# A change to a kernel

A Trainium2 kernel in raw Bass. Each change is traced through the code before it is run; then its result is given, and at the end why.

## The inputs

The reference program's inputs, by name, type and shape:

~~~text
x: float32 [3125, 256]
src: int32 [53125]
dst: int32 [53125]
L0_gnn_ln1_w: float32 [256]
L0_gnn_ln1_b: float32 [256]
L0_gnn_ln2_w: float32 [256]
L0_gnn_ln2_b: float32 [256]
L0_gnn_wq: float32 [256, 256]
L0_gnn_bq: float32 [256]
L0_gnn_wk: float32 [256, 256]
L0_gnn_bk: float32 [256]
L0_gnn_wv: float32 [256, 256]
L0_gnn_bv: float32 [256]
L0_gnn_wskip: float32 [256, 256]
L0_gnn_bskip: float32 [256]
L0_gnn_w1: float32 [256, 512]
L0_gnn_b1: float32 [512]
L0_gnn_w2: float32 [512, 256]
L0_gnn_b2: float32 [256]
L0_ffn_Wr: float32 [256, 8]
L0_ffn_br: float32 [8]
L0_ffn_W1: float32 [8, 256, 512]
L0_ffn_b1: float32 [8, 512]
L0_ffn_W2: float32 [8, 512, 256]
L0_ffn_b2: float32 [8, 256]
L0_ffn_gamma: float32 [256]
L0_ffn_beta: float32 [256]
L1_gnn_W1: float32 [256, 256]
L1_gnn_b1: float32 [256]
L1_gnn_W2: float32 [256, 256]
L1_gnn_b2: float32 [256]
L1_gnn_a: float32 [1]
L1_ffn_Wr: float32 [256, 8]
L1_ffn_br: float32 [8]
L1_ffn_ln_g: float32 [8, 256]
L1_ffn_ln_b: float32 [8, 256]
L1_ffn_W1: float32 [8, 256, 1024]
L1_ffn_b1: float32 [8, 1024]
L1_ffn_W2: float32 [8, 1024, 256]
L1_ffn_b2: float32 [8, 256]
~~~

## The kernel

This version passes the check below. Parts that the changes do not touch are left out, as marked.

~~~python
from contextlib import ExitStack
import math
import concourse.bass as bass
from concourse import mybir
F32 = mybir.dt.float32
F16 = mybir.dt.float16
BF16 = mybir.dt.bfloat16
I32 = mybir.dt.int32
ALU = mybir.AluOpType
ACT = mybir.ActivationFunctionType
AX = mybir.AxisListType.X
P = 128
N = 3125
D = 256
KD = D // P
E = 53125
HEADS = 4
C = D // HEADS
NT = (N + P - 1) // P
TAIL = N - (NT - 1) * P
EC = (E + P - 1) // P
RING = 8
ET = ((E + NT * (P - 1)) // P + RING) // RING * RING
EXPERTS = 8
EPS = 1e-5
FAR = 1e30
# ... lines 27 to 32 stand in the diff
def at(i, n=1):
    return bass.ds(i, n)
def flat(ap):
    return ap.rearrange("p o d -> p (o d)")
class Scope:
    def __init__(self, nc, ctx, tag):
        self.nc, self.ctx, self.tag = nc, ctx, tag
        self.sems = []
# ... lines 41 to 45 left out
    def sb(self, name, shape, dt=F32):
        return self.ctx.enter_context(self.nc.sbuf_tensor(f"{name}_{self.tag}", shape, dt))
    def ps(self, name, shape, dt=F32):
        return self.ctx.enter_context(self.nc.psum_tensor(f"{name}_{self.tag}", shape, dt))
    def sem(self, name):
        self.sems.append(self.nc.alloc_semaphore(f"{name}_{self.tag}"))
        return self.sems[-1]
def chained(dve, sem):
    step = [0]
    def then(ins):
        step[0] += 1
        ins.then_inc(sem, 1)
        dve.wait_ge(sem, step[0])
    return then
def row(dram, n=D):
    return dram.rearrange("(o d) -> o d", o=1).to_broadcast([P, n])
def constants(nc, sc):
# ... lines 63 to 65 left out
         "real": sc.sb("real", [P, P]), "ident": sc.sb("ident", [P, P]), "ident_b": sc.sb("ident_b", [P, P], BF16),
         "ones_b": sc.sb("ones_b", [P, P], BF16)}
    with ExitStack() as inner:
        filled = Scope(nc, inner, "const").sem("filled")
        block = inner.enter_context(nc.Block())
        @block.gpsimd
        def _(pool):
# ... lines 73 to 77 left out
            nc.gpsimd.memset(c["ones"][:, :], 1.0).then_inc(filled, 1)
# ... lines 79 to 87 left out
def load_nodes(nc, x, X):
    with ExitStack() as ctx:
        sc = Scope(nc, ctx, "load")
        cleared, loaded = sc.sem("cleared"), sc.sem("loaded")
        block = ctx.enter_context(nc.Block())
        @block.vector
        def _(dve):
            nc.vector.memset(X[:, NT - 1, :], 0.0).then_inc(cleared, 1)
        @block.sync
        def _(sp):
            sp.dma_start(X[:, 0:NT - 1, :], x[0:(NT - 1) * P, :].rearrange("(b p) d -> p b d", p=P)).then_inc(loaded, 16)
# ... lines 99 to 114 stand in the diff
        oth_i = sc.sb("oth_i", [P, EC], I32)
        tmp_i = sc.sb("tmp_i", [P, EC], I32)
        bucket_f = sc.sb("bucket_f", [P, EC])
        pay = sc.sb("pay", [P, 3, EC])
        member = sc.sb("member", [P, NT, EC])
        running = sc.sb("running", [P, NT, EC])
        zero = sc.sb("zero", [P, 1])
        count = sc.sb("count", [P, NT])
        upto = sc.sb("upto", [P, NT])
        ti = sc.sb("ti", [P, NT], I32)
        tf = sc.sb("tf", [P, NT])
        first = sc.sb("first", [P, NT])
        offset = sc.sb("offset", [P, NT])
        pos_f = sc.sb("pos_f", [P, EC])
        tile_f = sc.sb("tile_f", [P, EC])
        lane_f = sc.sb("lane_f", [P, EC])
        bfl = sc.sb("bfl", [1, ETX])
# ... lines 132 to 137 stand in the diff
        ps = [sc.ps(f"sorted{k}", [P, 512]) for k in range(3)]
        ps_before = sc.ps("before", [P, NT])
        ps_total = sc.ps("total", [P, NT])
# ... lines 141 to 146 stand in the diff
        def _(sp):
            sp.wait_ge(padded, 2)
            for dram, tile in ((key, key_i), (other, oth_i)):
# ... lines 150 to 155 stand in the diff
            nc.vector.memset(key_i[:, :], NT * P).then_inc(padded, 1)
            nc.vector.memset(oth_i[:, :], 0).then_inc(padded, 1)
            nc.vector.memset(zero[:, :], 0.0)
            nc.vector.memset(other_of[:, ET:ETX], 0)
            nc.vector.memset(local_of[:, ET:ETX], -1.0)
            nc.vector.memset(bucket_of[:, :], 0)
            nc.vector.memset(zl[:, :], 0.0)
            then(nc.vector.memset(zr[:, :], 0.0))
            dve.wait_ge(loaded, 64)
            then(nc.vector.tensor_scalar(tmp_i[:, :], key_i[:, :], 7, None, ALU.arith_shift_right))
# ... lines 166 to 179 left out
            nc.vector.tensor_tensor(count[:, 1:NT], upto[:, 1:NT], upto[:, 0:NT - 1], ALU.subtract).then_inc(counted, 1)
            dve.wait_ge(summed, 1)
# ... lines 182 to 201 left out
                then(nc.vector.tensor_tensor(begun, consts["iota_tf"][0:1, h * half:(h + 1) * half, None].to_broadcast([1, half, NT]),
                                             first[0:1, None, :].to_broadcast([1, half, NT]), ALU.is_ge))
                then(nc.vector.tensor_reduce(bfl[:, h * half:(h + 1) * half], begun, AX, ALU.add))
            then(nc.vector.tensor_scalar(bucket_of[:, LEAD:LEAD + ETX], bfl[:, :], -1.0, None, ALU.add))
            nc.vector.sem_inc(onehots_used, 2)
            with dve.Fori(0, EC // 2) as i:
                for u in range(2):
                    j = i * 2 + u
                    dve.wait_ge(onehots_used, j + 1)
                    nc.vector.tensor_scalar(in_tile[:, u, :], consts["iota_t"][:, :], tile_f[:, at(j)], None,
                                            ALU.is_equal).then_inc(onehots, 1)
                    for k in range(3):
                        nc.vector.tensor_scalar(in_lane[:, u, k, :], consts["iota_l"][:, :], lane_f[:, at(j)],
                                                pay[:, k, at(j)], ALU.is_equal, ALU.mult).then_inc(onehots, 1)
# ... lines 216 to 223 left out
            nc.tensor.matmul(ps_before[:, :], consts["below"][:, :], count[:, :], start=True, stop=True)
            nc.tensor.matmul(ps_total[:, :], consts["ones"][:, :], count[:, :], start=True, stop=True).then_inc(summed, 1)
# ... lines 226 to 234 left out
def layer_norm(nc, tag, src, dst, gamma=None, beta=None, add_to=None):
    with ExitStack() as ctx:
        sc = Scope(nc, ctx, tag)
# ... lines 238 to 243 left out
        loaded, chain, deviated = sc.sem("loaded"), sc.sem("chain"), sc.sem("deviated")
        stats_done, aggregated, scaled = sc.sem("stats_done"), sc.sem("aggregated"), sc.sem("scaled")
        block = ctx.enter_context(nc.Block())
        @block.sync
        def _(sp):
            if gamma is not None:
                sp.dma_start(g_row[:, :], row(gamma)).then_inc(loaded, 16)
                sp.dma_start(b_row[:, :], row(beta)).then_inc(loaded, 16)
        @block.scalar
        def _(act):
            act.wait_ge(aggregated, NT + 1)
            nc.scalar.activation(rstd[:, :], moments[:, :, 1], ACT.Sqrt, bias=eps[:, 0:1]).then_inc(deviated, 1)
# ... lines 256 to 284 left out
        sc = Scope(nc, ctx, tag)
        r = sc.sb("r", [P, D])
        loaded, chain = sc.sem("loaded"), sc.sem("chain")
        block = ctx.enter_context(nc.Block())
        @block.sync
        def _(sp):
            if row_dram is not None:
                sp.dma_start(r[:, :], row(row_dram)).then_inc(loaded, 16)
        @block.vector
        def _(dve):
            if row_dram is not None:
                dve.wait_ge(loaded, 16)
            work(r, chained(dve, chain))
# ... lines 298 to 302 left out
        sc = Scope(nc, ctx, tag)
# ... lines 304 to 307 left out
        ps_turn = [sc.ps(f"turn{u}", [P, D]) for u in range(2)]
        out = [sc.ps(f"out{u}", [P, max(width, 512) if width > 256 else width]) for u in range(2)]
        loaded, stored = sc.sem("loaded"), sc.sem("stored")
        pool_placed, pe_turned, act_turned = sc.sem("pool_placed"), sc.sem("pe_turned"), sc.sem("act_turned")
        pe_projected, dve_handled = sc.sem("pe_projected"), sc.sem("dve_handled")
        block = ctx.enter_context(nc.Block())
        @block.sync
        def _(sp):
            for dram, c0 in weights:
                sp.dma_start(W[:, :, c0:c0 + dram.shape[1]], dram.rearrange("(k p) n -> p k n", p=P)).then_inc(loaded, 16)
            for dram, c0 in bias_rows:
                sp.dma_start(biases[:, c0:c0 + dram.shape[0]], row(dram, dram.shape[0])).then_inc(loaded, 16)
            if stores:
                sp.wait_ge(dve_handled, (NT + 2) * steps)
                for table, buf in stores:
                    sp.dma_start(table.rearrange("(b p) d -> p b d", p=P), buf[:, :, :]).then_inc(stored, 16)
                sp.wait_ge(stored, 16 * len(stores))
        @block.gpsimd
        def _(pool):
            def body(t0, n):
                for u in range(n):
                    pool.wait_ge(pe_turned, t0 * 2 + (u + 1) * 2)
                    nc.gpsimd.tensor_copy(placed[:, u, :], flat(source[:, at(t0 + u), :])).then_inc(pool_placed, 1)
            in_pairs(pool, body)
# ... lines 332 to 354 left out
        def _(act):
            nc.scalar.sem_inc(act_turned, 2)
            def body(t0, n):
                for u in range(n):
                    act.wait_ge(pe_turned, t0 * 2 + (u + 3) * 2)
                    act.wait_ge(pe_projected, t0 + (u + 1))
                    nc.scalar.activation(turned[:, u, :], ps_turn[u][:, :], ACT.Copy).then_inc(act_turned, 1)
            in_pairs(act, body)
# ... lines 363 to 369 left out
                    def then(ins):
                        made[0] += 1
                        ins.then_inc(dve_handled, 1)
# ... lines 373 to 378 left out
        sc = Scope(nc, ctx, tag)
        placed = sc.sb("placed", [P, 2, D])
        ps_turn = [sc.ps(f"turn{u}", [P, D]) for u in range(2)]
        pool_placed, pe_turned, act_turned = sc.sem("pool_placed"), sc.sem("pe_turned"), sc.sem("act_turned")
        block = ctx.enter_context(nc.Block())
        @block.gpsimd
        def _(pool):
            def body(t0, n):
                for u in range(n):
                    pool.wait_ge(pe_turned, t0 * 2 + (u + 1) * 2)
                    nc.gpsimd.tensor_copy(placed[:, u, :], flat(source[:, at(t0 + u), :])).then_inc(pool_placed, 1)
            in_pairs(pool, body)
        @block.tensor
        def _(pe):
            nc.tensor.sem_inc(pe_turned, 4)
            def body(t0, n):
                for u in range(n):
                    pe.wait_ge(pool_placed, t0 + (u + 1))
                    pe.wait_ge(act_turned, t0 + (u + 1))
                    for k in range(KD):
                        nc.tensor.transpose(ps_turn[u][:, k * P:(k + 1) * P], placed[:, u, k * P:(k + 1) * P],
                                            consts["ident"][:, :]).then_inc(pe_turned, 1)
            in_pairs(pe, body)
        @block.scalar
        def _(act):
            nc.scalar.sem_inc(act_turned, 2)
            def body(t0, n):
                for u in range(n):
                    act.wait_ge(pe_turned, t0 * 2 + (u + 3) * 2)
                    nc.scalar.activation(dest[:, :, at((t0 + u) * P, P)], ps_turn[u][:, :].rearrange("p (k n) -> p k n", k=KD),
                                         ACT.Copy).then_inc(act_turned, 1)
            in_pairs(act, body)
# ... lines 411 to 414 left out
SLOTS = 4
LEAD = 4
# ... lines 417 to 422 left out
def done(eng, sem, i, s, lag=0):
# ... lines 424 to 435 left out
    shape = [P, n, P]
# ... lines 437 to 439 left out
    local_of, other_of, bucket_of = edges
    with ExitStack() as ctx:
        sc = Scope(nc, ctx, "score")
        rows = sc.sb("rows", [P, RING, D])
# ... lines 444 to 451 left out
        ps_turn = [sc.ps(f"turn{u}", [P, STEP * P]) for u in range(2)]
        ps_q = [sc.ps(f"q{u}", [P, STEP * D]) for u in range(2)]
        ps_all = [sc.ps(f"all{u}", [P, STEP, HEADS * P]) for u in range(2)]
        gathered = [sc.sem(f"gathered{r}") for r in range(RING)]
        indexed, begun, cleared = sc.sem("indexed"), sc.sem("begun"), sc.sem("cleared")
        dve_onehot, pe_turned, act_turned, act_away = (sc.sem(s) for s in ("dve_onehot", "pe_turned", "act_turned", "act_away"))
# ... lines 458 to 460 left out
        block = ctx.enter_context(nc.Block())
        @block.gpsimd
        def _(pool):
            gather_rows(nc, pool, k_table, rows, index, indexed, begun, gathered)
# ... lines 465 to 470 left out
            def turn(i, s):
                u, v = s % 2, s % SLOTS
                done(act, pe_turned, i, s)
                done(act, pe_q, i, s, SLOTS)
                nc.scalar.activation(turned[:, v, :, :].rearrange("p g e -> p (g e)"), ps_turn[u][:, :],
                                     ACT.Copy).then_inc(act_turned, 1)
                done(act, pe_all, i, s, SLOTS)
                nc.scalar.activation(away[:, v, :, :].rearrange("p g e -> p (g e)"), ps_turn[u][:, :], ACT.Copy, bias=-FAR,
                                     scale=FAR).then_inc(act_away, 1)
# ... lines 480 to 493 left out
            def turn(i, s):
                u = s % 2
                done(pe, dve_onehot, i, s)
                done(pe, act_away, i, s, 2)
                for g in range(STEP):
                    tr = nc.tensor.transpose(ps_turn[u][:, g * P:(g + 1) * P], onehot[:, u, g, :], consts["ident"][:, :])
                tr.then_inc(pe_turned, 1)
# ... lines 501 to 609 left out
    local_of, other_of, bucket_of = edges
    with ExitStack() as ctx:
        sc = Scope(nc, ctx, "attend")
        rows = sc.sb("rows", [P, RING, D])
# ... lines 614 to 618 left out
        ps_turn = [sc.ps(f"turn{u}", [P, BANK]) for u in range(2)]
        ps_most = [sc.ps(f"most{u}", [P, BANK]) for u in range(2)]
        ps_sum = [[sc.ps(f"sum{u}{g}", [P, BANK]) for g in range(STEP)] for u in range(2)]
        gathered = [sc.sem(f"gathered{r}") for r in range(RING)]
        indexed, begun, cleared, each_added = sc.sem("indexed"), sc.sem("begun"), sc.sem("cleared"), sc.sem("each_added")
        dve_onehot, pe_turned, act_turned, pe_most = (sc.sem(s) for s in ("dve_onehot", "pe_turned", "act_turned", "pe_most"))
        dve_less, act_exp, dve_message, pe_summed = (sc.sem(s) for s in ("dve_less", "act_exp", "dve_message", "pe_summed"))
        block = ctx.enter_context(nc.Block())
        @block.gpsimd
        def _(pool):
            gather_rows(nc, pool, v_table, rows, index, indexed, begun, gathered)
# ... lines 630 to 635 left out
            def turn(i, s):
                u = s % 2
                done(act, pe_turned, i, s)
                done(act, pe_most, i, s, 2)
                nc.scalar.activation(turned[:, u, :, :].rearrange("p g e -> p (g e)"), ps_turn[u][:, 0:STEP * P],
                                     ACT.Copy).then_inc(act_turned, 1)
# ... lines 642 to 660 left out
            def turn(i, s):
                u = s % 2
                done(pe, dve_onehot, i, s)
                done(pe, act_turned, i, s, 2)
                for g in range(STEP):
                    tr = nc.tensor.transpose(ps_turn[u][:, g * P:(g + 1) * P], onehot[:, s % SLOTS, g, :],
                                             consts["ident"][:, :])
                tr.then_inc(pe_turned, 1)
# ... lines 669 to 749 left out
    cur = flat(total[:, at(buckets[LEAD + s * STEP + g]), 0:width])
# ... lines 751 to 753 left out
    local_of, other_of, bucket_of = edges
    with ExitStack() as ctx:
        sc = Scope(nc, ctx, tag)
        rows = sc.sb("rows", [P, RING, D + 1])
# ... lines 758 to 760 left out
        gathered = [sc.sem(f"gathered{r}") for r in range(RING)]
        indexed, begun, cleared, each_added = sc.sem("indexed"), sc.sem("begun"), sc.sem("cleared"), sc.sem("each_added")
        dve_onehot, pe_summed = sc.sem("dve_onehot"), sc.sem("pe_summed")
        block = ctx.enter_context(nc.Block())
        @block.gpsimd
        def _(pool):
            gather_rows(nc, pool, table, rows, index, indexed, begun, gathered)
        @block.scalar
        def _(act):
            for s in range(STEPS):
                copy_index(nc, index, other_of, s * STEP, s, indexed)
            with act.Fori(0, ET // RING) as i:
                for s in range(STEPS):
                    done(act, pe_summed, i, s)
                    copy_index(nc, index, other_of, i * RING + (s * STEP + RING), s, indexed)
# ... lines 776 to 809 left out
        sc = Scope(nc, ctx, "join")
        none = sc.sb("none", [P, NT, HEADS])
        chain = sc.sem("chain")
        block = ctx.enter_context(nc.Block())
# ... lines 814 to 825 left out
def divide_by_count(nc, tag, total, table=None, bias=None, slope=None, residual=None, dest=None, add_to=None):
    with ExitStack() as ctx:
        sc = Scope(nc, ctx, tag)
# ... lines 829 to 833 left out
        loaded, chain, divided, stored = sc.sem("loaded"), sc.sem("chain"), sc.sem("divided"), sc.sem("stored")
        block = ctx.enter_context(nc.Block())
        @block.sync
        def _(sp):
            if table is not None:
                sp.wait_ge(divided, 1)
                sp.dma_start(table.rearrange("(b p) d -> p b d", p=P), total[:, :, 0:D]).then_inc(stored, 16)
                sp.wait_ge(stored, 16)
            else:
                sp.dma_start(b_row[:, :], row(bias)).then_inc(loaded, 16)
                sp.dma_start(a[:, :], row(slope, 1)).then_inc(loaded, 16)
# ... lines 845 to 870 left out
    found = []
# ... lines 872 to 874 left out
        first = sc[f"first{n}"]
        one = sc[f"one{n}"]
        wide = [P, T, EXPERTS]
# ... lines 878 to 896 left out
def softmax_steps(nc, dve, then, peak, sums, x, T, exp_asked, exp_done, n):
    shape = [P, T, x.shape[2]]
    then(nc.vector.tensor_reduce(peak[:, :], x[:, :, :], AX, ALU.max))
    nc.vector.tensor_tensor(x[:, :, :], x[:, :, :], peak[:, :, None].to_broadcast(shape), ALU.subtract).then_inc(exp_asked, 1)
# ... lines 901 to 904 left out
def route_all(nc, consts, U, Wr, br, chosen, gate):
    capacity = float(math.ceil(N * 1.25 / EXPERTS))
    with ExitStack() as ctx:
        sc = Scope(nc, ctx, "route")
        wr = sc.sb("wr", [P, D, EXPERTS])
        wide = sc.sb("wide", [P, D, EXPERTS])
# ... lines 911 to 914 left out
        over = sc.sb("over", [P, 1, EXPERTS])
        two = sc.sb("two", [P, 1, 2])
        peak, sums = sc.sb("peak", [P, 1]), sc.sb("sums", [P, 1])
        tops = top_buffers(sc, 1)
        total = sc.ps("total", [P, D])
        loaded, chain, summed = sc.sem("loaded"), sc.sem("chain"), sc.sem("summed")
        exp_asked, exp_done = sc.sem("exp_asked"), sc.sem("exp_done")
        block = ctx.enter_context(nc.Block())
        @block.sync
        def _(sp):
            sp.dma_start(wr[:, :, :].rearrange("p d e -> p (d e)"), row(Wr.rearrange("d e -> (d e)"), D * EXPERTS)).then_inc(loaded, 16)
            sp.dma_start(br_row[:, 0, :], row(br, EXPERTS)).then_inc(loaded, 16)
        @block.tensor
        def _(pe):
            nc.tensor.matmul(total[:, :], consts["real"][:, :], U[:, NT - 1, :], start=True, stop=False)
            for t in range(NT - 1):
                mm = nc.tensor.matmul(total[:, :], consts["ones"][:, :], U[:, t, :], start=False, stop=(t == NT - 2))
            mm.then_inc(summed, 1)
        @block.scalar
        def _(act):
            for n, x in enumerate((rw, rw, two)):
                act.wait_ge(exp_asked, n + 1)
                nc.scalar.activation(x[:, :, :], x[:, :, :], ACT.Exp).then_inc(exp_done, 1)
        @block.vector
        def _(dve):
            then = chained(dve, chain)
            dve.wait_ge(loaded, 32)
            dve.wait_ge(summed, 1)
# ... lines 943 to 946 left out
            softmax_steps(nc, dve, then, peak, sums, rw, 1, exp_asked, exp_done, 1)
            then(nc.vector.tensor_scalar(load[:, :, :], rw[:, :, :], float(N), None, ALU.mult))
            then(nc.vector.tensor_scalar(over[:, :, :], load[:, :, :], capacity, None, ALU.max))
            then(nc.vector.reciprocal(over[:, :, :], over[:, :, :]))
            then(nc.vector.scalar_tensor_tensor(out=rw[:, :, :], in0=over[:, :, :], scalar=capacity, in1=rw[:, :, :],
                                                op0=ALU.mult, op1=ALU.mult))
            softmax_steps(nc, dve, then, peak, sums, rw, 1, exp_asked, exp_done, 2)
            found = top_two(nc, tops, then, consts, rw, 1)
            for n, (best, first, one) in enumerate(found):
                then(nc.vector.tensor_copy(two[:, 0, n:n + 1], best[:, :]))
# ... lines 957 to 969 stand in the diff
        def _(sp):
            sp.dma_start(br_row[:, :], row(br, EXPERTS)).then_inc(loaded, 16)
        @block.scalar
# ... lines 973 to 991 stand in the diff
    slots = min(2, experts)
    half = GW // 2
    with ExitStack() as ctx:
        sc = Scope(nc, ctx, tag)
        w1 = [sc.sb(f"w1_{s}", [P, KD, F]) for s in range(slots)]
        w2 = [sc.sb(f"w2_{s}", [P, J, D]) for s in range(slots)]
        b1c = [sc.sb(f"b1_{s}", [P, J]) for s in range(slots)]
        b2r = [sc.sb(f"b2_{s}", [P, D]) for s in range(slots)]
        gc = [sc.sb(f"gc_{s}", [P, KD]) for s in range(slots)]
        bc = [sc.sb(f"bc_{s}", [P, KD]) for s in range(slots)]
        xe = sc.sb("xe", [P, KD, GW])
        hid = sc.sb("hid", [P, J, GW])
        part = sc.sb("part", [P, 2, D])
        ps_h = [sc.ps(f"h{u}", [P, 2, 512]) for u in range(2)]
        ps_y = [sc.ps(f"y{u}", [P, D]) for u in range(2)]
        loaded = [sc.sem(f"loaded{s}") for s in range(slots)]
        weights_used, pool_x, pe_h, act_h = (sc.sem(s) for s in ("weights_used", "pool_x", "pe_h", "act_h"))
        pe_y, dve_part, dve_acc = (sc.sem(s) for s in ("pe_y", "dve_part", "dve_acc"))
        loads = 4 + (2 if affine else 0)
        xs = KD * (2 if affine else 1)
        started = sc.sem("started")
        block = ctx.enter_context(nc.Block())
        def each(eng, body, before=None, after=None):
# ... lines 1015 to 1028 left out
        def _(sp):
            def load(s, ep):
# ... lines 1031 to 1033 left out
                sp.wait_ge(weights_used, e + 1) if chosen is None else None
# ... lines 1035 to 1041 left out
                for tile, dram in lot:
                    sp.dma_start(tile, dram, allow_slow_non_contiguous=True).then_inc(loaded[s], 16)
# ... lines 1044 to 1051 left out
        def _(pool):
            def body(s, e, g, step):
# ... lines 1054 to 1057 left out
                if affine:
                    pool.wait_ge(pool_x, step * xs + KD)
                    nc.gpsimd.sem_inc(started, 1)
                    for k in range(KD):
                        nc.gpsimd.tensor_scalar(xe[:, k, :], xe[:, k, :], gc[s][:, k:k + 1], bc[s][:, k:k + 1], ALU.mult,
                                                ALU.add).then_inc(pool_x, 1)
            def before(s, ep):
                pool.wait_ge(loaded[s], ep * (16 * loads) + 16 * loads)
                nc.gpsimd.sem_inc(started, 1)
            each(pool, body, before)
        @block.tensor
        def _(pe):
            nc.tensor.sem_inc(pe_h, 2)
            def before(s, ep):
                pe.wait_ge(loaded[s], ep * (16 * loads) + 16 * loads)
                nc.tensor.sem_inc(started, 1)
            def body(s, e, g, step):
                pe.wait_ge(pool_x, step * xs + xs)
                for j in range(J):
                    pe.wait_ge(act_h, step * J + (j + 1))
# ... lines 1078 to 1081 left out
                    mm.then_inc(pe_h, 1)
                pe.wait_ge(act_h, step * J + (J + 2))
                for v in range(GT):
                    pe.wait_ge(dve_part, step * GT + (v + 1 if v == 0 else v))
                    for j in range(J):
                        mm = nc.tensor.matmul(ps_y[v % 2][:, :], hid[:, j, v * P:(v + 1) * P], w2[s][:, j, :],
                                              start=(j == 0), stop=(j == J - 1))
                    mm.then_inc(pe_y, 1)
            each(pe, body, before)
        @block.scalar
        def _(act):
            nc.scalar.sem_inc(act_h, 2)
            def before(s, ep):
                act.wait_ge(loaded[s], ep * (16 * loads) + 16 * loads)
                nc.scalar.sem_inc(started, 1)
            def body(s, e, g, step):
                for j in range(J):
                    act.wait_ge(pe_h, step * J + (j + 3))
                    nc.scalar.activation(hid[:, j, :].rearrange("p (a n) -> p a n", a=2), ps_h[j % 2][:, :, 0:half], ACT.Gelu,
                                         bias=b1c[s][:, j:j + 1]).then_inc(act_h, 1)
            each(act, body, before)
        @block.vector
        def _(dve):
            nc.vector.sem_inc(dve_part, 1)
            nc.vector.sem_inc(dve_acc, 2)
            nc.vector.sem_inc(weights_used, slots)
            def before(s, ep):
                dve.wait_ge(loaded[s], ep * (16 * loads) + 16 * loads)
                nc.vector.sem_inc(started, 1)
            def body(s, e, g, step):
                for v in range(GT):
                    dve.wait_ge(pe_y, step * GT + (v + 1))
                    dve.wait_ge(dve_acc, step * GT + (v + 2))
                    nc.vector.tensor_tensor(part[:, v % 2, :], ps_y[v % 2][:, :], b2r[s][:, :], ALU.add).then_inc(dve_part, 1)
                    dve.wait_ge(dve_part, step * GT + (v + 2))
                    cur = flat(acc[:, at(g * GT + v), :])
                    nc.vector.scalar_tensor_tensor(out=cur, in0=part[:, v % 2, :], scalar=gate(g * GT + v, e, s), in1=cur,
                                                   op0=ALU.mult, op1=ALU.add).then_inc(dve_acc, 1)
            def after(s, ep):
                dve.wait_ge(dve_acc, (ep * slots + (s + 1)) * (GROUPS * GT) + 2)
                nc.vector.sem_inc(weights_used, 1)
            each(dve, body, before, after)
def program(nc, x, src, dst, ln1_w, ln1_b, ln2_w, ln2_b, wq, bq, wk, bk, wv, bv, wskip, bskip, w1, b1, w2, b2,
# ... lines 1125 to 1130 stand in the diff
        def edge_lists(name):
# ... lines 1132 to 1138 stand in the diff
        load_nodes(nc, x, X)
        layer_norm(nc, "ln_x0", X, U)
        with ExitStack() as part:
            loc = Scope(nc, part, "att")
            Q3 = loc.sb("Q3", [P, NT, 3 * D], BF16)
            with ExitStack() as inner:
                kv = Scope(nc, inner, "kv")
                H, K, V = kv.sb("H", [P, NT, D]), kv.sb("K", [P, NT, D]), kv.sb("V", [P, NT, D])
                layer_norm(nc, "ln_1", U, H, ln1_w, ln1_b)
                q, rest = kv.sb("q", [P, 2, D]), kv.sb("rest", [P, 2, D])
                def handle(u, t, ps, biases, then, settle):
# ... lines 1150 to 1153 left out
                    cur = flat(U[:, at(t), :])
# ... lines 1155 to 1177 left out
            total = loc.sb("total", [P, NT, AW])
# ... lines 1179 to 1182 left out
        with ExitStack() as part:
            loc = Scope(nc, part, "ff1")
            H, uT = loc.sb("H", [P, NT, D]), loc.sb("uT", [P, KD, NT * P])
# ... lines 1186 to 1188 left out
        with ExitStack() as part:
            loc = Scope(nc, part, "ff2")
            uT = loc.sb("uT", [P, KD, NT * P])
            chosen, gate = loc.sb("chosen", [1, 2], I32), loc.sb("gate", [P, 2])
# ... lines 1193 to 1197 left out
        with ExitStack() as part:
            loc = Scope(nc, part, "hyper")
            H, total = loc.sb("H", [P, NT, D]), loc.sb("total", [P, NT, AW])
            layer_norm(nc, "ln_x2", X, U)
            def handle(u, t, ps, biases, then, settle):
                then(nc.vector.tensor_copy(flat(H[:, at(t), :]), ps[:, :]))
            project(nc, "conv_1", c, U, [(hW1, 0)], [], D, 1, handle, [(tables[2], H)])
            edge_sums(nc, "to_dst_1", c, tables[2], by_dst, total)
            divide_by_count(nc, "mean_1", total, table=tables[3])
            edge_sums(nc, "to_src_1", c, tables[3], by_src, total)
            divide_by_count(nc, "act_1", total, bias=hb1, slope=slope, dest=H)
            project(nc, "conv_2", c, H, [(hW2, 0)], [], D, 1, handle, [(tables[4], H)])
            edge_sums(nc, "to_dst_2", c, tables[4], by_dst, total)
            divide_by_count(nc, "mean_2", total, table=tables[5])
            edge_sums(nc, "to_src_2", c, tables[5], by_src, total)
# ... lines 1213 to 1232 stand in the diff
        "L0_ffn_gamma", "L0_ffn_beta", "L1_gnn_W1", "L1_gnn_b1", "L1_gnn_W2", "L1_gnn_b2", "L1_gnn_a", "L1_ffn_Wr",
        "L1_ffn_br", "L1_ffn_ln_g", "L1_ffn_ln_b", "L1_ffn_W1", "L1_ffn_b1", "L1_ffn_W2", "L1_ffn_b2"]
def kernel(**inputs):
    import numpy as _np
    import concourse.bacc as _bacc
    from concourse import mybir as _mybir
    from concourse.bass_utils import run_bass_kernel_spmd as _run
    nc = _bacc.Bacc("TRN2", target_bir_lowering=False, num_devices=1)
# ... lines 1241 to 1249 left out
~~~

## The check

Each version is built for the chip and then run in the instruction-level simulator with its race detector on. The run must end, and the outputs must be finite and agree with the reference within bounds. A version can fail by a data race, a semaphore race, a deadlock, NaN or inf, wrong values, a read of memory that it has not written, or a refusal by the build. The simulator fills memory that was never written with NaN and refuses most reads of bytes that still belong to an earlier tile.

## Change 1, to the kernel above

~~~diff
--- before.py
+++ after.py
@@ -27,6 +27,9 @@
 GT = 5
 GROUPS = NT // GT
 GW = GT * P
+BT = 256
+BATCHES = (2 * N + EXPERTS * (BT - 1)) // BT
+WSLOTS = 4
 ETX = ET + RING
 BANK = 512
 AW = D + HEADS
@@ -99,16 +102,7 @@
             sp.wait_ge(cleared, 1)
             sp.dma_start(X[0:TAIL, NT - 1, :], x[(NT - 1) * P:N, :]).then_inc(loaded, 16)
             sp.wait_ge(loaded, 32)
-def store_nodes(nc, X, out):
-    with ExitStack() as ctx:
-        stored = Scope(nc, ctx, "store").sem("stored")
-        block = ctx.enter_context(nc.Block())
-        @block.sync
-        def _(sp):
-            sp.dma_start(out[0:(NT - 1) * P, :].rearrange("(b p) d -> p b d", p=P), X[:, 0:NT - 1, :]).then_inc(stored, 16)
-            sp.dma_start(out[(NT - 1) * P:N, :], X[0:TAIL, NT - 1, :]).then_inc(stored, 16)
-            sp.wait_ge(stored, 32)
-def sort_edges(nc, tag, key, other, consts, local_of, other_of, bucket_of):
+def sort_edges(nc, tag, key, other, consts, local_of, other_of, bucket_of, cleared=None):
     with ExitStack() as ctx:
         sc = Scope(nc, ctx, tag)
         key_i = sc.sb("key_i", [P, EC], I32)
@@ -132,6 +126,7 @@
         in_tile = sc.sb("in_tile", [P, 2, ET], F16)
         in_lane = sc.sb("in_lane", [P, 2, 3, P], F16)
         zl = sc.sb("zl", [P, P], F16)
+        zeros = sc.sb("zeros", [P, 8 * D])
         zr = sc.sb("zr", [P, ET], F16)
         merged = sc.sb("merged", [P, ET])
         begun = running[0:1, :, :].rearrange("p b j -> p (b j)")[:, 0:NT * (ETX // 2)].rearrange("p (t b) -> p t b", b=NT)
@@ -141,6 +136,7 @@
         loaded, padded, chain = sc.sem("loaded"), sc.sem("padded"), sc.sem("chain")
         counted, summed = sc.sem("counted"), sc.sem("summed")
         onehots, onehots_used = sc.sem("onehots"), sc.sem("onehots_used")
+        zeros_made, zeroed = sc.sem("zeros_made"), sc.sem("zeroed")
         full = E // EC
         block = ctx.enter_context(nc.Block())
         @block.sync
@@ -150,6 +146,17 @@
                 sp.dma_start(tile[0:full, :], dram[0:full * EC].rearrange("(p j) -> p j", j=EC)).then_inc(loaded, 16)
                 sp.dma_start(tile[full:full + 1, 0:E - full * EC],
                              dram[full * EC:E].rearrange("(p j) -> p j", p=1)).then_inc(loaded, 16)
+            if cleared is not None:
+                sp.wait_ge(zeros_made, 1)
+                pieces = BATCHES * BT // (8 * P)
+                table = cleared[0:BATCHES * BT, :].rearrange("(n p r) d -> n p (r d)", p=P, r=8)
+                for n in range(pieces):
+                    sp.dma_start(table[n, :, :], zeros[:, :]).then_inc(zeroed, 16)
+                sp.wait_ge(zeroed, 16 * pieces)
+        @block.gpsimd
+        def _(pool):
+            if cleared is not None:
+                nc.gpsimd.memset(zeros[:, :], 0.0).then_inc(zeros_made, 1)
         @block.vector
         def _(dve):
             then = chained(dve, chain)
@@ -957,13 +964,23 @@
                 then(nc.vector.tensor_scalar(chosen[:, n:n + 1], first[0:1, :], float(EXPERTS), None, ALU.add))
             softmax_steps(nc, dve, then, peak, sums, two, 1, exp_asked, exp_done, 3)
             then(nc.vector.tensor_copy(gate[:, :], two[:, 0, :]))
-def route_each(nc, consts, logits, br, gate):
+def route_each(nc, consts, logits, br, gate, put, get, expert_of):
     with ExitStack() as ctx:
         sc = Scope(nc, ctx, "each")
         br_row = sc.sb("br_row", [P, EXPERTS])
         peak, sums = sc.sb("peak", [P, NT]), sc.sb("sums", [P, NT])
         tops = top_buffers(sc, NT)
+        member = sc.sb("member", [P, EXPERTS, NT])
+        running = sc.sb("running", [P, EXPERTS, NT])
+        zero = sc.sb("zero", [P, 1])
+        upto, count = sc.sb("upto", [P, EXPERTS]), sc.sb("count", [P, EXPERTS])
+        batches_i, batches = sc.sb("batches_i", [P, EXPERTS], I32), sc.sb("batches", [P, EXPERTS])
+        first, offset = sc.sb("first", [P, EXPERTS]), sc.sb("offset", [P, EXPERTS])
+        place, missing = sc.sb("place", [P, NT]), sc.sb("missing", [P, NT])
+        begun, begun_sum = sc.sb("begun", [1, BATCHES, EXPERTS]), sc.sb("begun_sum", [1, BATCHES])
+        ps_before, ps_total = sc.ps("before", [P, BANK]), sc.ps("total", [P, BANK])
         loaded, chain, exp_asked, exp_done = sc.sem("loaded"), sc.sem("chain"), sc.sem("exp_asked"), sc.sem("exp_done")
+        counted, summed = sc.sem("counted"), sc.sem("summed")
         block = ctx.enter_context(nc.Block())
         wide = [P, NT, EXPERTS]
         @block.sync
@@ -973,19 +990,232 @@
         def _(act):
             act.wait_ge(exp_asked, 1)
             nc.scalar.activation(logits[:, :, :], logits[:, :, :], ACT.Exp).then_inc(exp_done, 1)
+        @block.tensor
+        def _(pe):
+            pe.wait_ge(counted, 1)
+            nc.tensor.matmul(ps_before[:, 0:EXPERTS], consts["below"][:, :], count[:, :], start=True, stop=True)
+            nc.tensor.matmul(ps_total[:, 0:EXPERTS], consts["ones"][:, :], count[:, :], start=True,
+                             stop=True).then_inc(summed, 1)
         @block.vector
         def _(dve):
             then = chained(dve, chain)
+            nc.vector.memset(zero[:, :], 0.0)
             dve.wait_ge(loaded, 16)
             then(nc.vector.tensor_tensor(logits[:, :, :], logits[:, :, :], br_row[:, None, :].to_broadcast(wide), ALU.add))
             softmax_steps(nc, dve, then, peak, sums, logits, NT, exp_asked, exp_done, 1)
-            (p1, _, one1), (p2, _, one2) = top_two(nc, tops, then, consts, logits, NT)
-            then(nc.vector.tensor_tensor(sums[:, :], p1[:, :], p2[:, :], ALU.add))
+            found = top_two(nc, tops, then, consts, logits, NT)
+            then(nc.vector.tensor_tensor(sums[:, :], found[0][0][:, :], found[1][0][:, :], ALU.add))
             then(nc.vector.reciprocal(sums[:, :], sums[:, :]))
-            for p, one in ((p1, one1), (p2, one2)):
-                then(nc.vector.tensor_tensor(p[:, :], p[:, :], sums[:, :], ALU.mult))
-                then(nc.vector.tensor_tensor(one[:, :, :], one[:, :, :], p[:, :, None].to_broadcast(wide), ALU.mult))
-            then(nc.vector.tensor_tensor(gate[:, :, :], one1[:, :, :], one2[:, :, :], ALU.add))
+            for k, (prob, _, one) in enumerate(found):
+                nc.vector.tensor_tensor(gate[:, :, k], prob[:, :], sums[:, :], ALU.mult)
+                last = one[:, NT - 1, :]
+                then(nc.vector.tensor_tensor(last, last, consts["real"][:, 0:EXPERTS], ALU.mult))
+            ones = [one[:, :, :].rearrange("p t e -> p e t") for _, _, one in found]
+            then(nc.vector.tensor_tensor(member[:, :, :], ones[0], ones[1], ALU.add))
+            then(nc.vector.tensor_tensor_scan(running[:, :, :].rearrange("p e t -> p (e t)"),
+                                              member[:, :, :].rearrange("p e t -> p (e t)"),
+                                              zero[:, 0:1].to_broadcast([P, EXPERTS * NT]), 0.0, ALU.add, ALU.add))
+            then(nc.vector.tensor_copy(upto[:, :], running[:, :, NT - 1]))
+            then(nc.vector.tensor_copy(count[:, 0:1], upto[:, 0:1]))
+            nc.vector.tensor_tensor(count[:, 1:], upto[:, 1:], upto[:, 0:EXPERTS - 1], ALU.subtract).then_inc(counted, 1)
+            dve.wait_ge(summed, 1)
+            then(nc.vector.tensor_scalar(batches_i[:, :], ps_total[:, 0:EXPERTS], float(BT - 1), None, ALU.add))
+            then(nc.vector.tensor_scalar(batches_i[:, :], batches_i[:, :], BT.bit_length() - 1, None, ALU.arith_shift_right))
+            then(nc.vector.tensor_copy(batches[:, :], batches_i[:, :]))
+            then(nc.vector.tensor_tensor_scan(first[:, :], batches[:, :], zero[:, 0:1].to_broadcast([P, EXPERTS]), 0.0,
+                                              ALU.add, ALU.add))
+            then(nc.vector.tensor_tensor(first[:, :], first[:, :], batches[:, :], ALU.subtract))
+            then(nc.vector.scalar_tensor_tensor(out=offset[:, :], in0=first[:, :], scalar=float(BT),
+                                                in1=ps_before[:, 0:EXPERTS], op0=ALU.mult, op1=ALU.add))
+            then(nc.vector.tensor_tensor(offset[:, 1:], offset[:, 1:], upto[:, 0:EXPERTS - 1], ALU.subtract))
+            then(nc.vector.tensor_tensor(running[:, :, :], running[:, :, :],
+                                         offset[:, :, None].to_broadcast([P, EXPERTS, NT]), ALU.add))
+            for k in range(2):
+                then(nc.vector.tensor_tensor(member[:, :, :], running[:, :, :], ones[k], ALU.mult))
+                then(nc.vector.tensor_reduce(place[:, :], member[:, :, :].rearrange("p e t -> p t e"), AX, ALU.add))
+                then(nc.vector.tensor_scalar(missing[:, :], place[:, :], 0.0, float(BATCHES * BT + 1), ALU.is_equal, ALU.mult))
+                then(nc.vector.tensor_tensor(missing[:, :], missing[:, :], place[:, :], ALU.add))
+                then(nc.vector.tensor_scalar(put[:, :, k], missing[:, :], -1.0, None, ALU.add))
+                then(nc.vector.tensor_scalar(get[:, :, k], place[:, :], -1.0, 0.0, ALU.add, ALU.max))
+            then(nc.vector.tensor_tensor(begun[:, :, :],
+                                         consts["iota_tf"][0:1, 0:BATCHES, None].to_broadcast([1, BATCHES, EXPERTS]),
+                                         first[0:1, None, :].to_broadcast([1, BATCHES, EXPERTS]), ALU.is_ge))
+            then(nc.vector.tensor_reduce(begun_sum[:, :], begun[:, :, :], AX, ALU.add))
+            then(nc.vector.tensor_scalar(expert_of[:, :], begun_sum[:, :], -1.0, None, ALU.add))
+def run_experts(nc, consts, U, put, expert_of, params, affine, batch_in, batch_out):
+    W1, b1, W2, b2 = params
+    F = W1.shape[2]
+    J = F // P
+    V = BT // P
+    with ExitStack() as ctx:
+        sc = Scope(nc, ctx, "experts")
+        slots = range(WSLOTS)
+        w1 = [sc.sb(f"w1_{s}", [P, KD, F]) for s in slots]
+        w2 = [sc.sb(f"w2_{s}", [P, J, D]) for s in slots]
+        b1c = [sc.sb(f"b1c{s}", [P, J]) for s in slots]
+        b2r = [sc.sb(f"b2r{s}", [P, D]) for s in slots]
+        gc = [sc.sb(f"gc{s}", [P, KD]) for s in slots]
+        bc = [sc.sb(f"bc{s}", [P, KD]) for s in slots]
+        x = [sc.sb(f"x{s}", [P, V, D]) for s in slots]
+        y = [sc.sb(f"out{s}", [P, V, D]) for s in slots]
+        xe = sc.sb("xe", [P, 2, KD, BT])
+        hid = sc.sb("hid", [P, J, BT])
+        ps_turn = [sc.ps(f"turn{u}", [P, KD * BT]) for u in range(2)]
+        ps_h = [sc.ps(f"h{u}", [P, BANK]) for u in range(2)]
+        ps_y = [sc.ps(f"y{u}", [P, BANK]) for u in range(2)]
+        loads = 6
+        loaded = [sc.sem(f"loaded{s}") for s in slots]
+        x_loaded = [sc.sem(f"x_loaded{s}") for s in slots]
+        stored = [sc.sem(f"stored{s}") for s in slots]
+        scattered = sc.sem("scattered")
+        pe_turned, dve_xe, pe_h, act_h, pe_y, dve_y = (sc.sem(n) for n in (
+            "pe_turned", "dve_xe", "pe_h", "act_h", "pe_y", "dve_y"))
+        block = ctx.enter_context(nc.Block())
+        rounds = BATCHES // WSLOTS
+        def each(eng, body):
+            for s in slots:
+                body(0, s, True, False)
+            with eng.Fori(1, rounds - 1) as i:
+                for s in slots:
+                    body(i, s, False, False)
+            for s in slots:
+                body(rounds - 1, s, False, s == WSLOTS - 1)
+        def rows_of(table, n):
+            return table[at(n * BT, BT), :].rearrange("(v p) d -> p v d", p=P)
+        @block.sync
+        def _(sp):
+            def load_weights(i, s):
+                e = sp.value_load(expert_of[0:1, at(i * WSLOTS + s)], min_val=0, max_val=EXPERTS - 1)
+                for tile, dram in ((w1[s][:, :, :], W1[at(e), :, :].rearrange("o (k p) f -> p (o k) f", p=P)),
+                                   (w2[s][:, :, :], W2[at(e), :, :].rearrange("o (j p) d -> p (o j) d", p=P)),
+                                   (b1c[s][:, :], b1[at(e), :].rearrange("o (j p) -> p (o j)", p=P)),
+                                   (b2r[s][:, :], b2[at(e), :].to_broadcast([P, D])),
+                                   (gc[s][:, :], affine[0][at(e), :].rearrange("o (k p) -> p (o k)", p=P)),
+                                   (bc[s][:, :], affine[1][at(e), :].rearrange("o (k p) -> p (o k)", p=P))):
+                    sp.dma_start(tile, dram, allow_slow_non_contiguous=True).then_inc(loaded[s], 16)
+            for s in slots:
+                load_weights(0, s)
+            sp.wait_ge(scattered, 16 * 2 * NT)
+            for s in slots:
+                sp.dma_start(x[s][:, :, :], rows_of(batch_in, s)).then_inc(x_loaded[s], 16)
+            with sp.Fori(1, rounds) as i:
+                for s in slots:
+                    sp.wait_ge(dve_y, i * (WSLOTS * V) + ((s + 1 - WSLOTS) * V + V))
+                    load_weights(i, s)
+                    sp.dma_start(x[s][:, :, :], rows_of(batch_in, i * WSLOTS + s)).then_inc(x_loaded[s], 16)
+        @block.gpsimd
+        def _(pool):
+            for t in range(NT):
+                for k in range(2):
+                    pool.indirect_dma_start(batch_in, bass.IndirectOffsetOnAxis(ap=put[:, t, k:k + 1], axis=0),
+                                            U[:, t, :], None).then_inc(scattered, 16)
+            def body(i, s, first, last):
+                n = i * WSLOTS + s
+                pool.wait_ge(dve_y, i * (WSLOTS * V) + ((s + 1) * V + V))
+                pool.dma_start(rows_of(batch_out, n), y[s][:, :, :]).then_inc(stored[s], 16)
+            each(pool, body)
+            for s in slots:
+                pool.wait_ge(stored[s], 16 * rounds)
+        @block.tensor
+        def _(pe):
+            def turn(i, s):
+                u = s % 2
+                pe.wait_ge(x_loaded[s], i * 16 + 16)
+                pe.wait_ge(dve_xe, i * (WSLOTS * KD) + (s + 1) * KD)
+                for k in range(KD):
+                    for v in range(V):
+                        tr = nc.tensor.transpose(ps_turn[u][:, k * BT + v * P:k * BT + (v + 1) * P],
+                                                 x[s][:, v, k * P:(k + 1) * P], consts["ident"][:, :])
+                tr.then_inc(pe_turned, 1)
+            def body(i, s, first, last):
+                u = s % 2
+                pe.wait_ge(loaded[s], i * (16 * loads) + 16 * loads)
+                pe.wait_ge(dve_xe, i * (WSLOTS * KD) + (s + 3) * KD)
+                for j in range(J):
+                    pe.wait_ge(act_h, i * (WSLOTS * J) + (s * J + j + 1))
+                    for k in range(KD):
+                        mm = nc.tensor.matmul(ps_h[j % 2][:, 0:BT], w1[s][:, k, j * P:(j + 1) * P], xe[:, u, k, :],
+                                              start=(k == 0), stop=(k == KD - 1))
+                    mm.then_inc(pe_h, 1)
+                if s < WSLOTS - 1:
+                    turn(i, s + 1)
+                elif not last:
+                    turn(i + 1, 0)
+                pe.wait_ge(act_h, i * (WSLOTS * J) + ((s + 1) * J + 2))
+                for v in range(V):
+                    pe.wait_ge(dve_y, i * (WSLOTS * V) + (s * V + v + 1))
+                    for j in range(J):
+                        mm = nc.tensor.matmul(ps_y[v][:, 0:D], hid[:, j, v * P:(v + 1) * P], w2[s][:, j, :],
+                                              start=(j == 0), stop=(j == J - 1))
+                    mm.then_inc(pe_y, 1)
+            turn(0, 0)
+            each(pe, body)
+        @block.scalar
+        def _(act):
+            nc.scalar.sem_inc(act_h, 2)
+            def body(i, s, first, last):
+                act.wait_ge(loaded[s], i * (16 * loads) + 16 * loads)
+                for j in range(J):
+                    act.wait_ge(pe_h, i * (WSLOTS * J) + (s * J + j + 1))
+                    nc.scalar.activation(hid[:, j, :], ps_h[j % 2][:, 0:BT], ACT.Gelu, bias=b1c[s][:, j:j + 1]).then_inc(act_h, 1)
+            each(act, body)
+        @block.vector
+        def _(dve):
+            nc.vector.sem_inc(dve_xe, 2 * KD)
+            nc.vector.sem_inc(dve_y, V)
+            def scale_shift(i, s):
+                dve.wait_ge(loaded[s], i * (16 * loads) + 16 * loads)
+                dve.wait_ge(pe_turned, i * WSLOTS + (s + 1))
+                for k in range(KD):
+                    nc.vector.tensor_scalar(xe[:, s % 2, k, :], ps_turn[s % 2][:, k * BT:(k + 1) * BT], gc[s][:, k:k + 1],
+                                            bc[s][:, k:k + 1], ALU.mult, ALU.add).then_inc(dve_xe, 1)
+            def body(i, s, first, last):
+                if s < WSLOTS - 1:
+                    scale_shift(i, s + 1)
+                elif not last:
+                    scale_shift(i + 1, 0)
+                if not first:
+                    dve.wait_ge(stored[s], i * 16)
+                for v in range(V):
+                    dve.wait_ge(pe_y, i * (WSLOTS * V) + (s * V + v + 1))
+                    nc.vector.tensor_tensor(y[s][:, v, :], ps_y[v][:, 0:D], b2r[s][:, :], ALU.add).then_inc(dve_y, 1)
+            scale_shift(0, 0)
+            each(dve, body)
+def join_experts(nc, batch_out, get, gate, X, out):
+    with ExitStack() as ctx:
+        sc = Scope(nc, ctx, "join_experts")
+        rows = sc.sb("rows", [P, NT, 2, D])
+        gathered = [sc.sem(f"gathered{g}") for g in range(GROUPS)]
+        chain, joined, stored = sc.sem("chain"), sc.sem("joined"), sc.sem("stored")
+        block = ctx.enter_context(nc.Block())
+        @block.gpsimd
+        def _(pool):
+            for t in range(NT):
+                for k in range(2):
+                    pool.indirect_dma_start(rows[:, t, k, :], None, batch_out,
+                                            bass.IndirectOffsetOnAxis(ap=get[:, t, k:k + 1], axis=0)).then_inc(
+                                                gathered[t // GT], 16)
+        @block.vector
+        def _(dve):
+            then = chained(dve, chain)
+            for g in range(GROUPS):
+                dve.wait_ge(gathered[g], 16 * 2 * GT)
+                lot = rows[:, g * GT:(g + 1) * GT, :, :]
+                cur = X[:, g * GT:(g + 1) * GT, :]
+                then(nc.vector.tensor_tensor(lot, lot, gate[:, g * GT:(g + 1) * GT, :, None].to_broadcast([P, GT, 2, D]),
+                                             ALU.mult))
+                then(nc.vector.tensor_tensor(cur, cur, lot[:, :, 0, :], ALU.add))
+                nc.vector.tensor_tensor(cur, cur, lot[:, :, 1, :], ALU.add).then_inc(joined, 1)
+        @block.sync
+        def _(sp):
+            for g in range(GROUPS):
+                sp.wait_ge(joined, g + 1)
+                full = GT if g < GROUPS - 1 else GT - 1
+                b0 = g * GT
+                sp.dma_start(out[b0 * P:(b0 + full) * P, :].rearrange("(b p) d -> p b d", p=P),
+                             X[:, b0:b0 + full, :]).then_inc(stored, 16)
+            sp.dma_start(out[(NT - 1) * P:N, :], X[0:TAIL, NT - 1, :]).then_inc(stored, 16)
+            sp.wait_ge(stored, 16 * (GROUPS + 1))
 def feed_forward(nc, tag, uT, acc, F, experts, params, gate, chosen=None, affine=None):
     W1, b1, W2, b2 = params
     J = F // P
@@ -1125,6 +1355,8 @@
             fWr, fbr, fW1, fb1, fW2, fb2, gamma, beta, hW1, hb1, hW2, hb2, slope,
             mWr, mbr, ln_g, ln_b, mW1, mb1, mW2, mb2, out):
     tables = [nc.dram_tensor(f"table{n}", (NT * P, D), F32, kind="Internal").ap() for n in range(6)]
+    batch_in = nc.dram_tensor("batch_in", (BATCHES * BT + 1, D), F32, kind="Internal").ap()
+    batch_out = nc.dram_tensor("batch_out", (BATCHES * BT, D), F32, kind="Internal").ap()
     with ExitStack() as ctx:
         keep = Scope(nc, ctx, "keep")
         c = constants(nc, keep)
@@ -1132,7 +1364,7 @@
             return (keep.sb(f"{name}_local", [P, ETX]), keep.sb(f"{name}_other", [P, ETX], I32),
                     keep.sb(f"{name}_bucket", [1, LEAD + ETX + LEAD], I32))
         by_dst, by_src = edge_lists("dst"), edge_lists("src")
-        sort_edges(nc, "sort_dst", dst, src, c, by_dst[0], by_dst[1], by_dst[2])
+        sort_edges(nc, "sort_dst", dst, src, c, by_dst[0], by_dst[1], by_dst[2], cleared=batch_in)
         sort_edges(nc, "sort_src", src, dst, c, by_src[0], by_src[1], by_src[2])
         X = keep.sb("X", [P, NT, D])
         U = keep.sb("U", [P, NT, D])
@@ -1213,20 +1445,18 @@
             divide_by_count(nc, "act_2", total, bias=hb2, slope=slope, residual=U, add_to=X)
         with ExitStack() as part:
             loc = Scope(nc, part, "moe")
-            uT = loc.sb("uT", [P, KD, NT * P])
-            gate = loc.sb("gate", [P, NT, EXPERTS])
+            gate = loc.sb("gate", [P, NT, 2])
             logits = loc.sb("logits", [P, NT, EXPERTS])
+            put, get = loc.sb("put", [P, NT, 2], I32), loc.sb("get", [P, NT, 2], I32)
+            expert_of = loc.sb("expert_of", [1, BATCHES], I32)
             layer_norm(nc, "ln_x3", X, U)
             def handle(u, t, ps, biases, then, settle):
                 then(nc.vector.tensor_copy(flat(logits[:, at(t), :]), ps[:, :]))
             project(nc, "logits", c, U, [(mWr, 0)], [], EXPERTS, 1, handle, [])
-            route_each(nc, c, logits, mbr, gate)
+            route_each(nc, c, logits, mbr, gate, put, get, expert_of)
             layer_norm(nc, "ln_4", U, U)
-            turn_nodes(nc, "turn_3", c, U, uT)
-            gates = gate[:, :, :].rearrange("p t e -> p (t e)")
-            feed_forward(nc, "ffn_3", uT, X, 4 * D, EXPERTS, (mW1, mb1, mW2, mb2),
-                         lambda t, e, s: gates[:, at(t * EXPERTS + e)], affine=(ln_g, ln_b))
-        store_nodes(nc, X, out)
+            run_experts(nc, c, U, put, expert_of, (mW1, mb1, mW2, mb2), (ln_g, ln_b), batch_in, batch_out)
+            join_experts(nc, batch_out, get, gate, X, out)
 _INS = ["x", "src", "dst", "L0_gnn_ln1_w", "L0_gnn_ln1_b", "L0_gnn_ln2_w", "L0_gnn_ln2_b", "L0_gnn_wq", "L0_gnn_bq",
         "L0_gnn_wk", "L0_gnn_bk", "L0_gnn_wv", "L0_gnn_bv", "L0_gnn_wskip", "L0_gnn_bskip", "L0_gnn_w1", "L0_gnn_b1",
         "L0_gnn_w2", "L0_gnn_b2", "L0_ffn_Wr", "L0_ffn_br", "L0_ffn_W1", "L0_ffn_b1", "L0_ffn_W2", "L0_ffn_b2",
~~~

### Trace

1. The hunks in order.
- Constants: `BT = 256`, `BATCHES = (6250 + 2040) // 256 = 32`, `WSLOTS = 4`.
- `store_nodes` removed; `sort_edges` gains `cleared`.
- `sort_edges` gains SBUF tile `zeros` [128, 2048] fp32, semaphores `zeros_made` and `zeroed`, zeroing DMAs on SP, a GpSimd memset.
- `route_each` gains counting tiles, two PSUM banks, `counted`, `summed`, and writes `gate`, `put`, `get`, `expert_of`.
- New `run_experts`: scatter into `batch_in`, four weight slots, six PSUM banks, 19 semaphores. New `join_experts`: gather, gate, add, store.
- `program`: DRAM `batch_in` (8193 rows), `batch_out` (8192 rows), the new calls.

2. Space in `sort_edges`. NT = 25, EC = 416, ET = (439 + 8) // 8 × 8 = 440, ETX = 448. Per partition: three I32 rows 4992, `bucket_f` 1664, `pay` 4992, `member` and `running` 83200, NT-wide tiles 604, three EC rows 4992, `bfl` 1792, `in_tile` 1760, `in_lane` 1536, `zl` 256, `zr` 880, `merged` 1760, `zeros` 8192: about 117 KB, plus edge lists of 11 KB. X and U come later. Far below 208 KiB.

3. Zeroing. `pieces = 8192 // 1024 = 8`; each piece is [128, 2048], matching `zeros`. `sp.wait_ge(zeros_made, 1)` follows the memset and `sp.wait_ge(zeroed, 128)` is the full count. Rows 0 to 8191 are written; row 8192 is only a scatter target and `rows_of` ends at 31 × 256 + 255.

4. Same-engine order in `route_each`. Does a bare instruction feed a later one unordered? The `zero` memset precedes several `then` waits before the scan. The bare write of `gate[:, :, k]` is followed by a chained multiply and is read only in a later block. `count[:, 1:]` carries `counted`, and `count[:, 0:1]` was waited for by `then`. PE reads `count` behind `pe.wait_ge(counted, 1)`; DVE reads both banks behind `dve.wait_ge(summed, 1)`, which hangs on the second matmul. The Trainium skill, "TensorE: Matmul & The Clock Gate", states that matmuls end in program order, so the first is complete too.

5. Routing arithmetic. `running` is an inclusive scan over (e, t); `offset[e] = first[e] × 256 + before[e] − upto[e−1]`, so `place` is a 1-based row, distinct per assignment. With remainder zero, the fp32 to I32 write is of whole numbers. The sum of ceil(count/256) is at most (6250 + 2040)/256 = 32.4, so at most 32 batches. Masked rows have `place` 0: `missing` = 8193, `put` = 8192, `get` = 0. `expert_of` = number of experts with `first <= b`, less one, lies in 0..7, and an empty expert is skipped because the next shares its `first`. The masking relies on `real` and `top_two`, whose filling lines are left out; `route_all` uses `real` as a partition mask over the tail tile, which fits.

6. The scatter. `pool.indirect_dma_start(batch_in, ...put[:, t, k:k + 1]..., U[:, t, :], None)` runs 50 times with no wait between. TAIL = 3125 − 3072 = 53, so at t = 24 partitions 53 to 127 hold `put` = 8192 for both k. Do two DMAs write the same bytes? The DMA (24, 0) writes row 8192 of `batch_in`, and (24, 1) writes it again. The only wait on `scattered` is `sp.wait_ge(scattered, 16 * 2 * NT)`, on SP, after both. The Trainium skill, "DMA: Bandwidth & Descriptors", states that two DMAs on one queue are ordered only by a wait on the first one's semaphore, and that scatter indices must be unique within one DMA. Both DMAs also repeat index 8192 75 times. Nothing reads the row, yet the two writes are unordered on every schedule: a write-after-write race in DRAM.

7. Space in `run_experts`. F = 1024, J = 8, V = 2. Per slot: 8192 + 8192 + 32 + 1024 + 16 + 2048 + 2048 = 21552, four slots 86208; `xe` 4096, `hid` 8192; X and U 51200; edge lists 11 KB. About 165 KB with the small tiles. PSUM: six full banks of eight.

8. Slot reloads on SP. For batch n = 4i + s the wait is `dve_y >= 8i + 2(s − 3) + 2` = 2(n − 3) + 2. After the seed of 2, batch m ends at 2 + 2(m + 1); m = n − 4 gives the same value. At n = 4: 4, batch 0 done; at n = 31: 58, batch 27 done. That add followed `pe_y`, so `w1`, `w2`, `x` are free on PE, and PE had waited for all eight Gelus, which frees `b1c`. `gc` and `bc` were read earlier in the DVE queue. Is `loaded[s]` raised past 96 before ACT has waited for 96? ACT's wait precedes its Gelus, which precede `pe_y`, which precedes `dve_y`; the same chain covers PE and DVE. No cycle: the reload that `scale_shift(1, 0)` in batch 3 waits for needs only batch 0 finished.

9. `ps_turn` and `xe`. `dve_xe` starts at 4; batch m ends at 2m + 6. `turn(n)` waits 2(n + 1), the end of batch n − 2, the previous reader of that bank. The body waits 2(n + 3), its own batch: 6 at n = 0, 68 at n = 31. `scale_shift(n + 1)` overwrites the `xe` half of batch n − 1 behind `pe_turned >= n + 2`, raised by a transpose issued after those matmuls, which therefore have ended.

10. `ps_h`, `hid`, `ps_y`. `act_h` starts at 2; PE waits 8n + j + 1, the Gelu two steps back on the same bank (3 at n = 0, j = 2). The second layer waits 8(n + 1) + 2, all Gelus. ACT rewrites `hid[:, j]` behind `pe_h >= 8n + j + 1`, a matmul issued after batch n − 1's second layer. `ps_y[v]` waits `dve_y >= 2n + v + 1`, the add of batch n − 1 on that bank. Early waits such as `act_h >= 1` are met only by the seed increment of 2, the first increment from that engine.

11. Stores and join. Pool waits 2(n + 1) + 2, both adds of batch n. DVE rewrites `y[s]` behind `stored[s] >= 16i`; the next store needs those adds, so the count is unambiguous. All 32 batches are stored, so every `get` row is written, and rows without a token come from zeros and stay finite. `gathered[g]` is waited at its full 160. The tail store follows `joined >= 5`; `stored` ends at 96. `rows` is 51200 bytes and fits.

12. Weighing. The pipeline waits close in steps 8 to 11, space fits, and the routing arithmetic gives the reference's rows. The one open fault is step 6: two scatter DMAs both write dump row 8192 with no wait between them, regardless of schedule. It is met at the end of the scatter, before any expert batch runs. How the detector follows data-dependent destinations, the Trainium skill does not say. The forecast is a data race on `batch_in`.

Verdict before the run: it fails with a data race (chance of passing: 36 in 100).

### Result

The version failed with a data race.

~~~text
RaceCondition: Single-core race (core 0)
WRITE(batch_in) without proper synchronization with prior op WRITE(batch_in) that updates scattered_experts to 784, but this WRITE only waited on scattered_experts >= 0 since its last clear or decrement (1354 increments before that are not counted). Both are SDMA packets (numbered per (queue, engine) ring, over the whole run, in the order their producers registered them): prior is packets on SWDGE queue 0 (qPoolDynamic) engines 5,6,7,8,9,10,11,12,13,14,15 (#2688 on engine 0); current is packets on SWDGE queue 0 (qPoolDynamic) engines 5,6,7,8,9,10,11,12,13,14,15 (#2689 on engine 0): the two DMA [cut]
Prior Instruction I-7915 :  PL DMACopy out=[dt.float32@batch_in_set:[[256, 8193], [1, 256]]] in=[dt.float32@U_keep_set+6144:[[6400, 128], [1, 256]], dt.int32@put_moe_set+48:[[50, 128], [1, 1]], R[Pool_last_index_7913]] queue=qPoolDynamic mode=Copy oob_is_err=True cce_op=AluOpType.bypass single_packet=False ant_dge_precooked=False  update:S[scattered_experts]+=16
Current Instruction I-7918 :  PL DMACopy out=[dt.float32@batch_in_set:[[256, 8193], [1, 256]]] in=[dt.float32@U_keep_set+6144:[[6400, 128], [1, 256]], dt.int32@put_moe_set+49:[[50, 128], [1, 1]], R[Pool_last_index_7916]] queue=qPoolDynamic mode=Copy oob_is_err=True cce_op=AluOpType.bypass single_packet=False ant_dge_precooked=False  update:S[scattered_experts]+=16
~~~

## Trying a fix

Step 6 found this fault: 784 = 49 × 16 is the count after `scattered` for (24, 0), I-7915; I-7918 is (24, 1). Offsets `put`+48, +49 and `U`+6144 confirm t = 24. Leaving the padded partitions out removes repeats between and within both DMAs; a wait would leave the latter.

~~~diff
--- before.py
+++ after.py
@@ -1107,7 +1107,8 @@
         def _(pool):
             for t in range(NT):
+                live = P if t < NT - 1 else TAIL
                 for k in range(2):
-                    pool.indirect_dma_start(batch_in, bass.IndirectOffsetOnAxis(ap=put[:, t, k:k + 1], axis=0),
-                                            U[:, t, :], None).then_inc(scattered, 16)
+                    pool.indirect_dma_start(batch_in, bass.IndirectOffsetOnAxis(ap=put[0:live, t, k:k + 1], axis=0),
+                                            U[0:live, t, :], None).then_inc(scattered, 16)
             def body(i, s, first, last):
                 n = i * WSLOTS + s
~~~

Each of the 3125 real tokens has two distinct places, so the 6250 written rows are disjoint and row 8192 is neither written nor read. Fifty DMAs still raise `scattered` to 800, and no tile or semaphore is added. The new risk is a 53-partition indirect DMA. The expert pipeline and `join_experts` have not yet run to an end, so a race or wrong value there may have been hidden; steps 8 to 11 close their waits on recount. Chance of passing: 73 in 100.

The patched version passed the check.

The pass confirms that without partitions 53 to 127 of t = 24 the race is gone, and that a scatter from 53 partitions builds and completes; the patched version was not run on a chip. It does not show whether the check would object to the repeats inside one DMA. The patch cures the fault, adds no wait and gives up nothing of the change. The two `missing` lines and the last row of `batch_in` now serve no written row and could go, if the line that writes `put` then reads `place`.

## Why change 1 failed

The rule is in the Trainium skill, "DMA: Bandwidth & Descriptors": a shared queue does not order the writes of two DMAs and is not a substitute for a wait on the first one's semaphore. The same page asks for unique indices within one DMA and says that one writer's data stays.

Before the change no printed line scattered rows: the tables of `NT * P` rows have a row for each padded lane, and `store_nodes` left the padded lanes out with `X[0:TAIL, NT - 1, :]`.

In the failing version no line reads the dump row, so a chip's outputs would not depend on the order (not run); only the checker objects.

The trace in hindsight. The forecast was right. Step 6 decided it: it found the pair of DMAs that the message names.

The failing run settles the doubt of step 12, since the detector reported two writes whose destinations come from data. The index repeated 75 times inside one DMA, named in step 6, is gone from the patched version too. Step 5 rested on left-out lines for `real` and `top_two`, and said so; the patched version keeps that masking unchanged.

To carry over. When a change adds indirect scatters that send padded or masked rows to a dump row, compute the destination index of those rows for each DMA and check whether two DMAs with no semaphore wait between them share it, even if nothing reads that row.
